# A change to a kernel

A Trainium2 kernel in raw Bass. Each change is traced through the code before it is run; then its result is given, and at the end why.

## The inputs

From the reference program:

~~~python
kernel_name = 'mk_conv_seq_d4_conv_nchw16_77a9bd'
~~~

The reference program's inputs, by name, type and shape:

~~~text
x: float32 [4, 16, 512, 512]
L0_conv_pos_w: float32 [16, 1, 3, 3]
L0_conv_pos_b: float32 [16]
L0_conv_alpha1: float32 [1, 1, 16]
L0_conv_beta1: float32 [1, 1, 16]
L0_conv_color1: float32 [16, 16]
L0_conv_qkv_w: float32 [48, 16]
L0_conv_qkv_b: float32 [48]
L0_conv_proj_w: float32 [16, 16]
L0_conv_proj_b: float32 [16]
L0_conv_alpha2: float32 [1, 1, 16]
L0_conv_beta2: float32 [1, 1, 16]
L0_conv_color2: float32 [16, 16]
L0_conv_fc1_w: float32 [64, 16]
L0_conv_fc1_b: float32 [64]
L0_conv_fc2_w: float32 [16, 64]
L0_conv_fc2_b: float32 [16]
L1_conv_w1: float32 [16, 16, 3, 3]
L1_conv_b1: float32 [16]
L1_conv_w2: float32 [16, 16, 3, 3]
L1_conv_b2: float32 [16]
L2_conv_w1: float32 [16, 16, 3, 3]
L2_conv_b1: float32 [16]
L2_conv_w2: float32 [16, 16, 3, 3]
L2_conv_b2: float32 [16]
L3_conv_w1: float32 [16, 16, 3, 3]
L3_conv_b1: float32 [16]
L3_conv_w2: float32 [16, 16, 3, 3]
L3_conv_b2: float32 [16]
~~~

## The kernel

This version passes the check below. Parts that the changes do not touch are left out, as marked.

~~~python
from contextlib import ExitStack
import concourse.bass as bass
from concourse import mybir
F32 = mybir.dt.float32
F16 = mybir.dt.float16
ACT = mybir.ActivationFunctionType
ALU = mybir.AluOpType
AX = mybir.AxisListType
P = 128
C = 16
R = 8
TAPS = 3
IMAGES, H, W = 4, 512, 512
BPI = H // R
NB = 4
GROUPS = IMAGES * BPI // NB
GPI = BPI // NB
PB = IMAGES * (BPI + 1) + 1
WP = W + 2
EDGE = TAPS * 2 * C
UNROLL = 4
LAG = 2
def padded(g):
    return g * NB + g // GPI
def clear_borders(nc, tiles, cleared):
    for tile in tiles:
        for c0 in (0, W):
            nc.gpsimd.memset(tile[:, :, c0:c0 + 2], 0.0).then_inc(cleared, 1)
def load_edges(q, tile, above, below, g, done):
    for tap in range(TAPS):
        for t, src, skip in ((0, above, 0), (1, below, 2)):
            p0 = (tap * 2 + t) * C
            q.dma_start(tile[p0:p0 + C, :, TAPS - 1 - tap:TAPS - 1 - tap + W],
                        src[:, bass.ds(padded(g) + skip, NB), :]).then_inc(done, 16)
EDGE_LOADS = 2 * TAPS
def convolve(nc, out, taps, x, edge, edge_wait):
    for tap in range(TAPS):
        for wpart, part in PRODUCTS:
            for n in range(NB):
                nc.tensor.matmul(out[n][:, :], taps[:, wpart, tap, :], x[:, part, n, tap:tap + W],
                                 start=(tap == 0 and wpart == part == 0), stop=False)
    edge_wait()
    for i, (wpart, part) in enumerate(PRODUCTS):
        for n in range(NB):
            last = nc.tensor.matmul(out[n][:, :], taps[0:EDGE, wpart, TAPS, :], edge[:, part, n, 1:1 + W],
                                    start=False, stop=(i == len(PRODUCTS) - 1))
    return last
PRODUCTS = ((0, 0), (0, 1), (1, 0))
def split_taps(nc, dve, taps, parts, done, done_before):
    nc.vector.tensor_copy(parts[:, 0, :, :], taps[:, :, :]).then_inc(done, 1)
    dve.wait_ge(done, done_before + 1)
    nc.vector.tensor_tensor(parts[:, 1, :, :], taps[:, :, :], parts[:, 0, :, :], ALU.subtract).then_inc(done, 1)
def within(t, first, end):
    return not isinstance(t, int) or first <= t < end
def steps(eng, body, last_step):
    for t in range(UNROLL):
        body(t, t, t // 2)
    rounds = GROUPS // UNROLL
    with eng.Fori(1, rounds) as k:
        for u in range(UNROLL):
            body(k * UNROLL + u, u, k * (UNROLL // 2) + u // 2)
    for t in range(GROUPS, last_step + 1):
        body(t, t % UNROLL, t // 2)
def zero_borders(nc, padded_tensors, edge_tensors, edge_parts):
    with ExitStack() as ctx:
        zeros = ctx.enter_context(nc.sbuf_tensor("zeros", [P, IMAGES + 1, W], F32))
        zeros16 = ctx.enter_context(nc.sbuf_tensor("zeros16", [C, IMAGES + 1, W], F16))
        zeroed = ctx.enter_context(nc.semaphore("zeroed"))
        stored = ctx.enter_context(nc.semaphore("borders_stored"))
        block = ctx.enter_context(nc.Block())
        @block.vector
        def _(dve):
            nc.vector.memset(zeros[:, :, :], 0.0).then_inc(zeroed, 1)
            nc.vector.memset(zeros16[:, :, :], 0.0).then_inc(zeroed, 1)
        @block.sync
        def _(sp):
            sp.wait_ge(zeroed, 2)
            n = 0
            for t in padded_tensors:
                sp.dma_start(t.rearrange("b p x -> p b x")[:, ::BPI + 1, :], zeros[:, :, :]).then_inc(stored, 16)
                n += 1
            for e, zero in [(e, zeros) for e in edge_tensors] + [(e[part], zeros16) for e in edge_parts for part in range(2)]:
                for which in range(2):
                    sp.dma_start(e[which].rearrange("b c x -> c b x")[:, ::BPI + 1, :],
                                 zero[0:C, :, :]).then_inc(stored, 16)
                    n += 1
            sp.wait_ge(stored, 16 * n)
def position_conv(nc, x, taps_d, center_d, bias_d, edges, y):
    with ExitStack() as ctx:
        sb = lambda name, shape, dt=F32: ctx.enter_context(nc.sbuf_tensor(name, shape, dt))
        sem = lambda name: ctx.enter_context(nc.semaphore(name))
        taps = sb("pos_taps", [P, TAPS + 1, P])
        center = sb("pos_center", [P, P])
        bias = sb("pos_bias", [P, 1])
        xt = [sb(f"pos_x{s}", [P, NB, WP]) for s in range(UNROLL)]
        et = [sb(f"pos_edge{s}", [EDGE, NB, WP]) for s in range(2)]
        taps_parts = sb("pos_taps_parts", [P, 2, TAPS + 1, P], F16)
        x_parts = [sb(f"pos_x_parts{s}", [P, 2, NB, WP], F16) for s in range(2)]
        edge_parts = [sb(f"pos_edge_parts{s}", [EDGE, 2, NB, WP], F16) for s in range(2)]
        yt = [sb(f"pos_y{s}", [P, NB, W]) for s in range(2)]
        ps = [[ctx.enter_context(nc.psum_tensor(f"pos_ps{s}_{n}", [P, W], F32)) for n in range(NB)] for s in range(2)]
        weights_in, weights_ready, cleared, edges_made = sem("p_win"), sem("p_wready"), sem("p_clear"), sem("p_edges")
        x_in = [sem(f"p_x_in{s}") for s in range(UNROLL)]
        e_in = [sem(f"p_e_in{s}") for s in range(2)]
        high, low = sem("p_high"), sem("p_low")
        conv_done, y_ready = sem("p_conv"), sem("p_y")
        y_out = [sem(f"p_y_out{s}") for s in range(2)]
        block = ctx.enter_context(nc.Block())
        @block.sync
        def _(sp):
            sp.dma_start(taps[:, :, :], taps_d).then_inc(weights_in, 16)
            sp.dma_start(center[:, :], center_d).then_inc(weights_in, 16)
            sp.dma_start(bias[:, :], bias_d).then_inc(weights_in, 16)
            for which, row in ((0, 0), (1, R - 1)):
                for b in range(IMAGES):
                    at = b * (BPI + 1) + 1
                    sp.dma_start(edges[which, at:at + BPI].rearrange("i c w -> i c w"),
                                 x[b].rearrange("c (i r) w -> r i c w", r=R)[row]).then_inc(edges_made, 16)
            sp.wait_ge(cleared, 2 * (UNROLL + 2))
            def load(t, s, half):
                if isinstance(t, int) and t >= GROUPS:
                    return
                if not isinstance(t, int) or t >= UNROLL:
                    sp.wait_ge(low, 2 * (t - UNROLL + 1))
                for r in range(R):
                    src = x.rearrange("b c h w -> c b (h w)")
                    off = (t % GPI) * (NB * R * W)
                    win = src[:, t // GPI, bass.ds(off, NB * R * W)]
                    win = win.rearrange("c (n r w) -> r c n w", r=R, w=W)[r]
                    sp.dma_start(xt[s][r * C:(r + 1) * C, :, 1:1 + W], win).then_inc(x_in[s], 16)
                if isinstance(t, int) and t == 0:
                    sp.wait_ge(edges_made, 16 * 2 * IMAGES)
                if within(t, 2, GROUPS):
                    sp.wait_ge(low, 2 * (t - 1))
                load_edges(sp, et[s % 2], edges[1].rearrange("b c w -> c b w"),
                           edges[0].rearrange("b c w -> c b w"), t, e_in[s % 2])
            steps(sp, load, GROUPS - 1)
        @block.gpsimd
        def _(pool):
            clear_borders(nc, xt + et, cleared)
            def store(t, s, half):
                pool.wait_ge(y_ready, (t + 1))
                for r in range(R):
                    dst = y.rearrange("b (c r) w -> r c b w", r=R)[r][:, bass.ds(padded(t) + 1, NB), :]
                    pool.dma_start(dst, yt[s % 2][r * C:(r + 1) * C, :, :]).then_inc(y_out[s % 2], 16)
            steps(pool, store, GROUPS - 1)
            for s in range(2):
                pool.wait_ge(y_out[s], 16 * R * GROUPS // 2)
        @block.vector
        def _(dve):
            dve.wait_ge(weights_in, 48)
            nc.vector.tensor_tensor(taps[:, 1, :], taps[:, 1, :], center[:, :], ALU.add).then_inc(weights_ready, 1)
            dve.wait_ge(weights_ready, 1)
            split_taps(nc, dve, taps, taps_parts, weights_ready, 1)
            def lows(t, s, half):
                for i, (src, parts) in enumerate(((xt[s], x_parts[s % 2]), (et[s % 2], edge_parts[s % 2]))):
                    dve.wait_ge(high, 2 * t + i + 1)
                    nc.vector.tensor_tensor(parts[:, 1, :, :], src[:, :, :], parts[:, 0, :, :], ALU.subtract).then_inc(low, 1)
            steps(dve, lows, GROUPS - 1)
        @block.tensor
        def _(pe):
            pe.wait_ge(weights_ready, 3)
            def conv(t, s, half):
                pe.wait_ge(low, 2 * t + 1)
                if not isinstance(t, int) or t >= 2:
                    pe.wait_ge(y_ready, t - 1)
                convolve(nc, ps[s % 2], taps_parts, x_parts[s % 2], edge_parts[s % 2],
                         lambda: pe.wait_ge(low, 2 * t + 2)).then_inc(conv_done, 1)
            steps(pe, conv, GROUPS - 1)
        @block.scalar
        def _(act):
            act.wait_ge(weights_in, 48)
            def evacuate(t, s, half):
                if within(t, 0, GROUPS):
                    act.wait_ge(x_in[s], (t // UNROLL + 1) * 16 * R)
                    if within(t, 2, GROUPS):
                        act.wait_ge(conv_done, t - 1)
                    nc.scalar.copy(x_parts[s % 2][:, 0, :, :], xt[s][:, :, :]).then_inc(high, 1)
                    act.wait_ge(e_in[s % 2], (half + 1) * 16 * EDGE_LOADS)
                    nc.scalar.copy(edge_parts[s % 2][:, 0, :, :], et[s % 2][:, :, :]).then_inc(high, 1)
                if within(t, 1, GROUPS + 1):
                    gs = (s - 1) % 2
                    act.wait_ge(conv_done, t)
                    if within(t, 3, GROUPS + 1):
                        act.wait_ge(y_out[gs], (half - (1 - s % 2)) * 16 * R)
                    for n in range(NB):
                        last = nc.scalar.activation(yt[gs][:, n, :], ps[gs][n][:, :], ACT.Identity, bias=bias[:, 0:1])
                    last.then_inc(y_ready, 1)
            steps(act, evacuate, GROUPS)
def residual_pair(nc, name, taps1_d, taps2_d, b1_d, b2_d, src, src_rows_inner, dst, dst_image, h_edges):
    with ExitStack() as ctx:
        sb = lambda what, shape, dt=F32: ctx.enter_context(nc.sbuf_tensor(f"{name}_{what}", shape, dt))
        sem = lambda what: ctx.enter_context(nc.semaphore(f"{name}_{what}"))
        taps1, taps2 = sb("taps1", [P, TAPS + 1, P]), sb("taps2", [P, TAPS + 1, P])
        parts1, parts2 = (sb(f"taps_parts{i}", [P, 2, TAPS + 1, P], F16) for i in range(2))
        b1, b2 = sb("b1", [P, 1]), sb("b2", [P, 1])
        xt = [sb(f"x{s}", [P, NB, WP]) for s in range(UNROLL)]
        x_parts = [sb(f"x_parts{s}", [P, 2, NB, WP], F16) for s in range(2)]
        xe = [sb(f"x_edge{s}", [EDGE, NB, WP]) for s in range(2)]
        xe_parts = [sb(f"x_edge_parts{s}", [EDGE, 2, NB, WP], F16) for s in range(2)]
        hidden = [sb(f"hidden{s}", [P, NB, W]) for s in range(2)]
        h_parts = [sb(f"h_parts{s}", [P, 2, NB, WP], F16) for s in range(UNROLL)]
        he_parts = [sb(f"h_edge_parts{s}", [EDGE, 2, NB, WP], F16) for s in range(2)]
        yt = [sb(f"y{s}", [P, NB, W]) for s in range(2)]
        ps1 = [ctx.enter_context(nc.psum_tensor(f"{name}_ps1_{n}", [P, W], F32)) for n in range(NB)]
        ps2 = [ctx.enter_context(nc.psum_tensor(f"{name}_ps2_{n}", [P, W], F32)) for n in range(NB)]
        weights_in, cleared = sem("weights_in"), sem("cleared")
        x_in, xe_in = [sem(f"x_in{s}") for s in range(UNROLL)], [sem(f"xe_in{s}") for s in range(2)]
        x_high, x_low, taps_split = sem("x_high"), sem("x_low"), sem("taps_split")
        h_high, h_low = sem("h_high"), sem("h_low")
        he_in = [sem(f"he_in{s}") for s in range(2)]
        conv1_done, h_ready, h_edges_out = sem("conv1_done"), sem("h_ready"), sem("h_edges_out")
        conv2_done, y_ready = sem("conv2_done"), sem("y_ready")
        y_out = [sem(f"y_out{s}") for s in range(2)]
        CLEARED = 2 * (UNROLL + 2 + 2 * UNROLL + 2 * 2)
        x_loads = R if src_rows_inner else 1
        y_stores = R if dst_image else 1
        block = ctx.enter_context(nc.Block())
        @block.sync
        def _(sp):
            for tile, d in ((taps1[:, :, :], taps1_d), (taps2[:, :, :], taps2_d), (b1[:, :], b1_d), (b2[:, :], b2_d)):
                sp.dma_start(tile, d).then_inc(weights_in, 16)
            sp.wait_ge(cleared, CLEARED)
            if src_rows_inner:
                above, below = (src.rearrange("b (c r) w -> r c b w", r=R)[r] for r in (R - 1, 0))
            else:
                above, below = (src.rearrange("b (r c) w -> r c b w", r=R)[r] for r in (R - 1, 0))
            def load(t, s, half):
                if within(t, 0, GROUPS):
                    if within(t, UNROLL, GROUPS):
                        sp.wait_ge(y_ready, t - UNROLL + 1)
                    blocks = bass.ds(padded(t) + 1, NB)
                    if src_rows_inner:
                        for r in range(R):
                            sp.dma_start(xt[s][r * C:(r + 1) * C, :, 1:1 + W],
                                         src.rearrange("b (c r) w -> r c b w", r=R)[r][:, blocks, :]).then_inc(x_in[s], 16)
                    else:
                        sp.dma_start(xt[s][:, :, 1:1 + W], src[blocks].rearrange("b p w -> p b w")).then_inc(x_in[s], 16)
                    if within(t, 2, GROUPS):
                        sp.wait_ge(x_low, 2 * (t - 1))
                    load_edges(sp, xe[s % 2], above, below, t, xe_in[s % 2])
                if within(t, LAG, GROUPS + LAG):
                    sp.wait_ge(h_edges_out, 64 * min(t, GROUPS) if isinstance(t, int) else 64 * t)
                    if within(t, LAG + 2, GROUPS + LAG):
                        sp.wait_ge(conv2_done, t - LAG - 1)
                    for part in range(2):
                        load_edges(sp, he_parts[s % 2][:, part, :, :], h_edges[part, 1].rearrange("b c w -> c b w"),
                                   h_edges[part, 0].rearrange("b c w -> c b w"), t - LAG, he_in[s % 2])
            steps(sp, load, GROUPS + LAG - 1)
        @block.gpsimd
        def _(pool):
            clear_borders(nc, xt + xe + [t[:, part, :, :] for t in h_parts + he_parts for part in range(2)], cleared)
            pool.wait_ge(cleared, CLEARED)
            def move(t, s, half):
                if within(t, 0, GROUPS):
                    pool.wait_ge(h_low, t + 1)
                    for part in range(2):
                        for which, p0 in ((0, 0), (1, P - C)):
                            pool.dma_start(h_edges[part, which].rearrange("b c w -> c b w")[:, bass.ds(padded(t) + 1, NB), :],
                                           h_parts[s][p0:p0 + C, part, :, 1:1 + W]).then_inc(h_edges_out, 16)
                if within(t, 3, GROUPS + 3):
                    g, gs = t - 3, (s - 3) % 2
                    pool.wait_ge(y_ready, t - 2)
                    if dst_image:
                        image = dst.rearrange("b c h w -> c b (h w)")[:, g // GPI, bass.ds(g % GPI * (NB * R * W), NB * R * W)]
                        image = image.rearrange("c (n r w) -> r c n w", r=R, w=W)
                        for r in range(R):
                            pool.dma_start(image[r], yt[gs][r * C:(r + 1) * C, :, :]).then_inc(y_out[gs], 16)
                    else:
                        pool.dma_start(dst[bass.ds(padded(g) + 1, NB)].rearrange("b p w -> p b w"),
                                       yt[gs][:, :, :]).then_inc(y_out[gs], 16)
            steps(pool, move, GROUPS + 2)
            for s in range(2):
                pool.wait_ge(y_out[s], 16 * y_stores * GROUPS // 2)
        @block.tensor
        def _(pe):
            pe.wait_ge(taps_split, 4)
            def conv(t, s, half):
                if within(t, 0, GROUPS):
                    pe.wait_ge(x_low, 2 * t + 1)
                    if within(t, 1, GROUPS):
                        pe.wait_ge(h_ready, t)
                    convolve(nc, ps1, parts1, x_parts[s % 2], xe_parts[s % 2],
                             lambda: pe.wait_ge(x_low, 2 * t + 2)).then_inc(conv1_done, 1)
                if within(t, LAG, GROUPS + LAG):
                    gs = (s - LAG) % UNROLL
                    pe.wait_ge(h_low, t - LAG + 1)
                    if within(t, LAG + 1, GROUPS + LAG):
                        pe.wait_ge(y_ready, t - LAG)
                    convolve(nc, ps2, parts2, h_parts[gs], he_parts[gs % 2],
                             lambda: pe.wait_ge(he_in[gs % 2], half * 2 * 16 * EDGE_LOADS)).then_inc(conv2_done, 1)
            steps(pe, conv, GROUPS + LAG - 1)
        @block.scalar
        def _(act):
            act.wait_ge(weights_in, 64)
            act.wait_ge(cleared, CLEARED)
            def highs(t, s, half):
                if within(t, 0, GROUPS):
                    act.wait_ge(x_in[s], (t // UNROLL + 1) * 16 * x_loads)
                    if within(t, 2, GROUPS):
                        act.wait_ge(conv1_done, t - 1)
                    nc.scalar.copy(x_parts[s % 2][:, 0, :, :], xt[s][:, :, :]).then_inc(x_high, 1)
                    act.wait_ge(xe_in[s % 2], (half + 1) * 16 * EDGE_LOADS)
                    nc.scalar.copy(xe_parts[s % 2][:, 0, :, :], xe[s % 2][:, :, :]).then_inc(x_high, 1)
                if within(t, 1, GROUPS + 1):
                    gs = (s - 1) % UNROLL
                    act.wait_ge(conv1_done, t)
                    if within(t, 3, GROUPS + 1):
                        act.wait_ge(h_low, t - 2)
                    for n in range(NB):
                        last = nc.scalar.activation(hidden[gs % 2][:, n, :], ps1[n][:, :], ACT.Relu, bias=b1[:, 0:1])
                    last.then_inc(h_ready, 1)
                    act.wait_ge(h_ready, t)
                    if within(t, UNROLL + 1, GROUPS + 1):
                        act.wait_ge(conv2_done, t - UNROLL)
                        act.wait_ge(h_edges_out, 64 * (t - UNROLL))
                    nc.scalar.copy(h_parts[gs][:, 0, :, 1:1 + W], hidden[gs % 2][:, :, :]).then_inc(h_high, 1)
            steps(act, highs, GROUPS)
        @block.vector
        def _(dve):
            dve.wait_ge(weights_in, 64)
            dve.wait_ge(cleared, CLEARED)
            split_taps(nc, dve, taps1, parts1, taps_split, 0)
            split_taps(nc, dve, taps2, parts2, taps_split, 2)
            def residual(t, s, half):
                if within(t, 0, GROUPS):
                    for i, (whole, parts) in enumerate(((xt[s], x_parts[s % 2]), (xe[s % 2], xe_parts[s % 2]))):
                        dve.wait_ge(x_high, 2 * t + i + 1)
                        nc.vector.tensor_tensor(parts[:, 1, :, :], whole[:, :, :], parts[:, 0, :, :],
                                                ALU.subtract).then_inc(x_low, 1)
                if within(t, 1, GROUPS + 1):
                    gs = (s - 1) % UNROLL
                    dve.wait_ge(h_high, t)
                    nc.vector.tensor_tensor(h_parts[gs][:, 1, :, 1:1 + W], hidden[gs % 2][:, :, :],
                                            h_parts[gs][:, 0, :, 1:1 + W], ALU.subtract).then_inc(h_low, 1)
                if not within(t, LAG, GROUPS + LAG):
                    return
                gs = (s - LAG) % UNROLL
                dve.wait_ge(conv2_done, t - LAG + 1)
                if within(t, LAG + 2, GROUPS + LAG):
                    dve.wait_ge(y_out[gs % 2], (half - 1) * 16 * y_stores)
                for n in range(NB):
                    last = nc.vector.scalar_tensor_tensor(yt[gs % 2][:, n, :], ps2[n][:, :], b2[:, 0:1],
                                                          xt[gs][:, n, 1:1 + W], ALU.add, ALU.add)
                last.then_inc(y_ready, 1)
            steps(dve, residual, GROUPS + LAG - 1)
SB = P // C
WS = 8
TOK = WS * WS
PAIRS = SB // 2
UW = 128
WIN = UW // WS
UPS = W // UW
UNITS = IMAGES * BPI // SB * UPS
HALF = 512
HALVES = 2
HW_ = UW // HALVES
WPH = WIN // HALVES
HEADS, HD = 2, C // 2
HID = 64
VC = C + HEADS
PARTS = 3
KROWS = PARTS * 2 * C
TOPS = PAIRS * HEADS
TOP_SCALE = 1024.0
BF16 = mybir.dt.bfloat16
def attention_mlp(nc, w_d, x, y):
    with ExitStack() as ctx:
        sb = lambda name, shape, dt=F32: ctx.enter_context(nc.sbuf_tensor("at_" + name, shape, dt))
        sem = lambda name: ctx.enter_context(nc.semaphore("at_" + name))
        bank = lambda name: ctx.enter_context(nc.psum_tensor("at_ps_" + name, [P, 512], F32))
# ... lines 372 to 376 left out
        bproj, by = sb("bproj", [P, 1]), sb("by", [P, 1])
        scratch = sb("scratch", [P, PAIRS, P])
        xt = [sb(f"x{s}", [P, R, UW]) for s in range(2)]
# ... lines 380 to 394 left out
        yt = [sb(f"y{s}", [P, R, UW]) for s in range(2)]
        with ExitStack() as c2:
            sem2 = lambda name: c2.enter_context(nc.semaphore("prep_" + name))
# ... lines 398 to 400 left out
            def _(sp):
                for name, d in w_d.items():
                    sp.dma_start(w[name][tuple(slice(None) for _ in d.shape)], d).then_inc(loaded, 16)
            @block.gpsimd
            def _(pool):
                nc.gpsimd.memset(ones[:, :], 1.0)
            @block.vector
            def _(dve):
                dve.wait_ge(loaded, 16 * len(w_d))
                nc.vector.tensor_copy(eye16[:, :], w["eye"][:, :])
                for t in ks:
                    for p in range(PAIRS):
                        nc.vector.tensor_copy(
                            t[KROWS:, p, :, :].rearrange("k w (h n) -> k w h n", h=HEADS),
                            w["top_rows"][KROWS:KROWS + TOPS, p, :].unsqueeze(1).unsqueeze(3).to_broadcast(
                                [TOPS, WIN, HEADS, TOK]))
                cols = w["cols"]
                for i in range(3):
                    nc.vector.tensor_scalar(scratch[:, i, :], w["qkv"][:, i, :], cols[:, 0:1],
                                            HD ** -0.5 if i == 0 else 1.0, ALU.mult, ALU.mult).then_inc(scaled, 1)
                dve.wait_ge(product, 1)
                nc.vector.tensor_copy(wqkv[:, :, :], misc[0][:, 0:3 * P].rearrange("p (i c) -> p i c", i=3)).then_inc(copied, 1)
                nc.vector.tensor_tensor(bqkv[:, :], misc[1][:, 0:3], cols[:, 4:7], ALU.add).then_inc(copied, 1)
                dve.wait_ge(copied, 2)
                nc.vector.tensor_scalar(bqkv[:, 0:1], bqkv[:, 0:1], HD ** -0.5, None, ALU.mult).then_inc(copied, 1)
                for p in range(PAIRS):
                    nc.vector.tensor_scalar(scratch[:, p, :], w["fc1"][:, p, :], cols[:, 2:3], None, ALU.mult).then_inc(scaled, 1)
                dve.wait_ge(product, 2)
                nc.vector.tensor_copy(w1[:, :, :], misc[0][:, :].rearrange("p (i c) -> p i c", i=PAIRS)).then_inc(copied, 1)
                nc.vector.tensor_tensor(bproj[:, :], misc[1][:, 3:4], cols[:, 7:8], ALU.add).then_inc(copied, 1)
                dve.wait_ge(copied, 5)
                nc.vector.tensor_tensor(by[:, :], bproj[:, :], cols[:, 9:10], ALU.add).then_inc(copied, 1)
                dve.wait_ge(product, 3)
                nc.vector.tensor_tensor(b1[:, :], misc[1][:, 4:5], cols[:, 8:9], ALU.add).then_inc(copied, 1)
            @block.tensor
            def _(pe):
                pe.wait_ge(loaded, 16 * len(w_d))
                cols = w["cols"]
                for i in range(3):
                    nc.tensor.matmul(misc[1][:, i:i + 1], w["qkv"][:, i, :], cols[:, 1:2], start=True, stop=True)
                pe.wait_ge(scaled, 3)
                for i in range(3):
                    last = nc.tensor.matmul(misc[0][:, i * P:(i + 1) * P], w["color1"][:, :], scratch[:, i, :], start=True, stop=True)
                last.then_inc(product, 1)
                pe.wait_ge(copied, 3)
                pe.wait_ge(scaled, 3 + PAIRS)
                for a in range(2):
                    nc.tensor.matmul(misc[1][:, 3:4], w["proj"][:, a, :], bqkv[:, 2:3], start=(a == 0), stop=(a == 1))
                for p in range(PAIRS):
                    last = nc.tensor.matmul(misc[0][:, p * P:(p + 1) * P], w["color2"][:, :], scratch[:, p, :], start=True, stop=True)
                last.then_inc(product, 1)
                pe.wait_ge(copied, 5)
                nc.tensor.matmul(misc[1][:, 4:5], w["fc1"][:, 0, :], cols[:, 3:4], start=True, stop=False)
                nc.tensor.matmul(misc[1][:, 4:5], w1[:, 0, :], bproj[:, 0:1], start=False, stop=True).then_inc(product, 1)
        x_copied, placed_ready = sem("x_copied"), sem("placed_ready")
        x_in = [sem(f"x_in{s}") for s in range(2)]
# ... lines 457 to 462 left out
        z_ready, fc1_done, hid_ready, fc2_done, y_ready = (sem(n) for n in ("z_ready", "fc1_done", "hid_ready", "fc2_done", "y_ready"))
        y_out = [sem(f"y_out{s}") for s in range(2)]
        block = ctx.enter_context(nc.Block())
        QK_MOVES = PARTS * PAIRS * 2
        LAST = UNITS + 1
# ... lines 468 to 470 left out
        def unit_at(sup, quarter):
            return lambda t: t[bass.ds(sup * SB + sup // (BPI // SB) + 1, SB)].rearrange(
                "b (c r) w -> (b c) r w", r=R)[:, :, bass.ds(quarter * UW, UW)]
        def run(eng, body, lag=0):
            for u in range(4):
                v = max(u - lag, 0)
                body(u, u % 2, unit_at(v // UPS, v % UPS))
            with eng.Fori(2, UNITS // 2) as k:
                m = k - lag // 2
                for s in range(2):
                    body(k * 2 + s, s, unit_at(m // 2, m % 2 * 2 + s))
            for u in range(UNITS, LAST + 1):
                v = u - lag
                body(u, u % 2, unit_at(v // UPS, v % UPS))
        @block.sync
        def _(sp):
            def move(u, s, window):
                if not has_in(u):
                    return
                if within(u, 2, UNITS):
                    sp.wait_ge(z_ready, HALVES * (u - 1))
                sp.dma_start(xt[s][:, :, :], window(x)).then_inc(x_in[s], 16)
                if within(u, 2, UNITS):
                    sp.wait_ge(t_done, WIN * (u - 1))
                for which, src, dst in ((1, k_headed, ks[s]), (0, q_sided, qs[s])):
                    sp.wait_ge(placed_ready, 8 * u + 8 - 4 * which)
                    for part in range(PARTS):
                        low = int(part == 1 + which)
                        for p in range(PAIRS):
                            stack = dst[part * 2 * C:(part + 1) * 2 * C, p]
                            sp.dma_start(stack.rearrange("k w n -> k (w n)") if which else stack,
                                         src[p * 2 * C:(p + 1) * 2 * C, low, :, :, :].rearrange("p w a n -> p (w a n)"))\
                                .then_inc(qk_in[s], 16)
            run(sp, move)
        @block.gpsimd
        def _(pool):
            def store(u, s, window):
                if has_in(u):
                    pool.wait_ge(x_in[s], (u // 2 + 1) * 16)
                    if within(u, 1, UNITS):
                        pool.wait_ge(v_done, 4 * u)
                    for h in range(HEADS):
                        nc.gpsimd.tensor_tensor(x_twice[:, :, h, :].rearrange("p w (r x) -> p w r x", x=WS),
                                                xt[s][:, :, :].rearrange("p r (w x) -> p w r x", x=WS),
                                                ones[:, :].unsqueeze(2).unsqueeze(3).to_broadcast([P, WIN, R, WS]),
                                                ALU.mult).then_inc(x_copied, 1)
                if has_mlp(u):
                    pool.wait_ge(y_ready, HALVES * (u - 1))
                    pool.dma_start(window(y), yt[s][:, :, :]).then_inc(y_out[s], 16)
            run(pool, store, lag=2)
            for s in range(2):
                pool.wait_ge(y_out[s], 16 * UNITS // 2)
        def columns(t, half):
            return t[:, :, half * HW_:(half + 1) * HW_]
        def by_window(t, half):
            return columns(t, half).rearrange("p r (w x) -> p w r x", x=WS)
        SLICES = WIN + 6
        PROJ, FC1, FC2, QK, V = {1: (0, 1)}, 2, {4: 0, 5: 1}, {6: 0, 7: 1, 8: 2, 9: 3}, {10: 0, 12: 1, 14: 2, 16: 3}
        PLACE = {8: (1, 0), 9: (1, 1), 10: (0, 0), 11: (0, 1)}
        qk_job = lambda q: (q % 2, 1 - q // 2)
        FC1_JOBS = HALVES * PAIRS
        NORMALIZED = WIN // 2
# ... lines 533 to 633 left out
            def step(u, s, _):
                for i in range(SLICES):
                    if has_att(u):
                        attend(u, s, i)
                    if has_mlp(u):
                        mlp(u, s, i)
                    if has_in(u):
                        project(u, s, i)
            run(pe, step)
        @block.scalar
        def _(act):
            def attend(u, s, i):
                b = u - 1
                if 1 <= i < WIN + 1:
                    j = i - 1
                    act.wait_ge(top_turned, WIN * b + j + 1)
                    nc.scalar.activation(qs[1 - s][KROWS:, :, j * P:(j + 1) * P],
                                         scores[j % 2][KROWS:KROWS + TOPS, 0:P].unsqueeze(1).to_broadcast([TOPS, PAIRS, P]),
                                         ACT.Copy, scale=1 / TOP_SCALE).then_inc(top_placed, 1)
                if 2 <= i < WIN + 2:
                    j = i - 2
                    act.wait_ge(t_done, WIN * b + j + 1)
                    if within(u, 2, UNITS + 1) or j >= 3:
                        act.wait_ge(pv_done, WIN * b + j - 2)
                    nc.scalar.activation(probs[j % 3][:, :], scores_t[j % 2][:, :], ACT.Exp).then_inc(probs_ready, 1)
            def step(u, s, _):
                for i in range(SLICES):
                    if has_att(u):
                        attend(u, s, i)
                    for j in range(FC1_JOBS if i == FC1 and has_mlp(u) else 0):
                        act.wait_ge(fc1_done, FC1_JOBS * (u - 2) + j + 1)
                        if within(u, 3, UNITS + 2) and j % PAIRS == 0:
                            act.wait_ge(fc2_done, HALVES * (u - 3) + j // PAIRS + 1)
                        nc.scalar.activation(hid[:, j // PAIRS, j % PAIRS, :], misc[j % 2][:, :], ACT.Gelu,
                                             bias=b1[:, 0:1]).then_inc(hid_ready, 1)
                    if i in QK and has_in(u):
                        half, which = qk_job(QK[i])
                        act.wait_ge(qk_done, 4 * u + QK[i] + 1)
                        if QK[i] == 0 and within(u, 1, UNITS):
                            act.wait_ge(placed_ready, 8 * u)
                        nc.scalar.activation(qk_split[:, 2 * which, half * HALF:(half + 1) * HALF], misc[QK[i] % 2][:, :],
                                             ACT.Identity, bias=bqkv[:, which:which + 1]).then_inc(qk_high, 1)
            run(act, step)
        @block.vector
        def _(dve):
            def mlp(u, s, i):
                c = u - 2
                for half in PROJ.get(i, ()):
                    dve.wait_ge(projected, HALVES * c + half + 1)
                    if within(u, 3, UNITS + 2) and half == 0:
                        dve.wait_ge(y_ready, HALVES * c)
                    nc.vector.tensor_tensor(
                        z[:, half, :].rearrange("p (r w x) -> p r w x", r=R, x=WS),
                        misc[half][:, :].rearrange("p (w r x) -> p r w x", r=R, x=WS),
                        columns(xt[s], half).rearrange("p r (w x) -> p r w x", x=WS), ALU.add).then_inc(z_ready, 1)
                if i in FC2:
                    half = FC2[i]
                    if half == 0 and within(u, 4, UNITS + 2):
                        dve.wait_ge(y_out[s], (8 * (u - s) - 16) if not isinstance(u, int) else 16 * (u // 2 - 1))
                    dve.wait_ge(fc2_done, HALVES * c + half + 1)
                    nc.vector.scalar_tensor_tensor(
                        columns(yt[s], half), misc[half][:, :].rearrange("p (r x) -> p r x", r=R), by[:, 0:1],
                        z[:, half, :].rearrange("p (r x) -> p r x", r=R), ALU.add, ALU.add).then_inc(y_ready, 1)
            def project(u, s, i):
                if i in QK:
# ... lines 699 to 702 left out
                    nc.vector.scalar_tensor_tensor(low, misc[QK[i] % 2][:, :], bqkv[:, which:which + 1], high,
                                                   ALU.add, ALU.subtract).then_inc(qk_parted, 1)
                if i in PLACE:
                    which, part = PLACE[i]
                    dst, marks = ((q_sided, w["sides"]), (k_headed, w["key_heads"]))[which]
                    dve.wait_ge(qk_parted, 4 * u + 4 - 2 * which)
                    if part == 0 and within(u, 2, UNITS):
                        dve.wait_ge(qk_in[1 - s], 8 * QK_MOVES * (u - s) + s * 16 * QK_MOVES if not isinstance(u, int)
                                    else 16 * QK_MOVES * ((u + 1) // 2))
                    elif part == 0 and u == 1:
                        dve.wait_ge(qk_in[0], 16 * QK_MOVES)
                    for copy in range(2):
                        nc.vector.tensor_scalar(dst[:, part, :, copy, :],
                                                qk_split[:, 2 * which + part, :].rearrange("p (w n) -> p w n", n=TOK),
                                                marks[:, copy:copy + 1], None, ALU.mult).then_inc(placed_ready, 1)
                if i in V:
                    dve.wait_ge(v_done, 4 * u + V[i] + 1)
# ... lines 720 to 745 left out
            def step(u, s, _):
                for i in range(SLICES):
                    if has_att(u):
                        attend(u, s, i)
                    if has_mlp(u):
                        mlp(u, s, i)
                    if has_in(u):
                        project(u, s, i)
            run(dve, step)
def program(nc, x, pos_taps, eye, pos_b, taps, conv_b, color1, qkv, proj, color2, fc1, fc2, cols, head_mask, sides,
            key_heads, top_rows, out):
    dram = lambda name, shape, dt=F32: nc.dram_tensor(name, shape, dt, kind="Internal").ap()
    y = [dram(f"y{i}", [PB, P, W]) for i in range(4)]
    edges_x = dram("edges_x", [2, PB, C, W])
    h_edges = [dram(f"edges_h{i}", [2, 2, PB, C, W], F16) for i in range(3)]
    zero_borders(nc, y, [edges_x], h_edges)
    position_conv(nc, x, pos_taps, eye, pos_b, edges_x, y[0])
    attention_mlp(nc, dict(color1=color1, qkv=qkv, proj=proj, color2=color2, fc1=fc1, fc2=fc2, cols=cols,
                           head_mask=head_mask, sides=sides, key_heads=key_heads, top_rows=top_rows, eye=eye),
                  y[0], y[1])
    for i in range(3):
        residual_pair(nc, f"layer{i + 1}", taps[2 * i], taps[2 * i + 1], conv_b[2 * i], conv_b[2 * i + 1],
                      y[i + 1], i == 0, out if i == 2 else y[i + 2], i == 2, h_edges[i])
_ORDER = ["x", "pos_taps", "eye", "pos_b", "taps", "conv_b", "color1", "qkv", "proj", "color2", "fc1", "fc2", "cols",
          "head_mask", "sides", "key_heads", "top_rows"]
def kernel(**inputs):
# ... lines 772 to 791 left out
    arrays = {"x": np.ascontiguousarray(a["x"]), "pos_taps": banded(depthwise), "eye": np.eye(P, dtype=np.float32),
              "pos_b": np.tile(a["L0_conv_pos_b"], R).reshape(P, 1),
              "taps": np.stack([banded(a[f"L{i}_conv_w{j}"]) for i in (1, 2, 3) for j in (1, 2)]),
              "conv_b": np.stack([np.tile(a[f"L{i}_conv_b{j}"], R).reshape(P, 1) for i in (1, 2, 3) for j in (1, 2)])}
    def diagonal(m, blocks=range(SB)):
        t = np.zeros((P, P), np.float32)
        for g in blocks:
            t[g * C:(g + 1) * C, g * C:(g + 1) * C] = m
        return t
# ... lines 801 to 808 left out
    column = lambda v: np.tile(v.reshape(-1), P // v.size)
# ... lines 810 to 815 left out
    arrays.update(
# ... lines 817 to 820 left out
        sides=np.repeat(np.tile(np.eye(2, dtype=np.float32), (PAIRS, 1)), C, axis=0),
        key_heads=np.repeat(np.tile(np.eye(HEADS, dtype=np.float32), (SB, 1)), HD, axis=0), top_rows=top_rows,
# ... lines 823 to 826 left out
    args = [nc.dram_tensor("in_" + k, arrays[k].shape, _mybir.dt.from_np(arrays[k].dtype), kind="ExternalInput").ap()
            for k in _ORDER]
    args.append(nc.dram_tensor("out", (IMAGES, C, H, W), F32, kind="ExternalOutput").ap())
# ... lines 830 to 833 left out
~~~

## The check

Each version is built for the chip and then run in the instruction-level simulator with its race detector on. The run must end, and the outputs must be finite and agree with the reference within bounds. A version can fail by a data race, a semaphore race, a deadlock, NaN or inf, wrong values, a read of memory that it has not written, or a refusal by the build. The simulator fills memory that was never written with NaN and refuses most reads of bytes that still belong to an earlier tile.

## Change 1, to the kernel above

~~~diff
--- before.py
+++ after.py
@@ -26,23 +26,26 @@
     for tile in tiles:
         for c0 in (0, W):
             nc.gpsimd.memset(tile[:, :, c0:c0 + 2], 0.0).then_inc(cleared, 1)
-def load_edges(q, tile, above, below, g, done):
+def load_edges(q, tile, above, below, g, done, parts=False):
     for tap in range(TAPS):
         for t, src, skip in ((0, above, 0), (1, below, 2)):
             p0 = (tap * 2 + t) * C
-            q.dma_start(tile[p0:p0 + C, :, TAPS - 1 - tap:TAPS - 1 - tap + W],
-                        src[:, bass.ds(padded(g) + skip, NB), :]).then_inc(done, 16)
+            blocks, x = bass.ds(padded(g) + skip, NB), slice(TAPS - 1 - tap, TAPS - 1 - tap + W)
+            if parts:
+                q.dma_start(tile[p0:p0 + C, :, :, x], src[:, blocks, :, :]).then_inc(done, 16)
+            else:
+                q.dma_start(tile[p0:p0 + C, :, x], src[:, blocks, :]).then_inc(done, 16)
 EDGE_LOADS = 2 * TAPS
 def convolve(nc, out, taps, x, edge, edge_wait):
     for tap in range(TAPS):
         for wpart, part in PRODUCTS:
             for n in range(NB):
-                nc.tensor.matmul(out[n][:, :], taps[:, wpart, tap, :], x[:, part, n, tap:tap + W],
+                nc.tensor.matmul(out[n][:, :], taps[:, wpart, tap, :], x[:, n, part, tap:tap + W],
                                  start=(tap == 0 and wpart == part == 0), stop=False)
     edge_wait()
     for i, (wpart, part) in enumerate(PRODUCTS):
         for n in range(NB):
-            last = nc.tensor.matmul(out[n][:, :], taps[0:EDGE, wpart, TAPS, :], edge[:, part, n, 1:1 + W],
+            last = nc.tensor.matmul(out[n][:, :], taps[0:EDGE, wpart, TAPS, :], edge[:, n, part, 1:1 + W],
                                     start=False, stop=(i == len(PRODUCTS) - 1))
     return last
 PRODUCTS = ((0, 0), (0, 1), (1, 0))
@@ -79,7 +82,7 @@
             for t in padded_tensors:
                 sp.dma_start(t.rearrange("b p x -> p b x")[:, ::BPI + 1, :], zeros[:, :, :]).then_inc(stored, 16)
                 n += 1
-            for e, zero in [(e, zeros) for e in edge_tensors] + [(e[part], zeros16) for e in edge_parts for part in range(2)]:
+            for e, zero in [(e, zeros) for e in edge_tensors] + [(e[:, :, part], zeros16) for e in edge_parts for part in range(2)]:
                 for which in range(2):
                     sp.dma_start(e[which].rearrange("b c x -> c b x")[:, ::BPI + 1, :],
                                  zero[0:C, :, :]).then_inc(stored, 16)
@@ -95,8 +98,8 @@
         xt = [sb(f"pos_x{s}", [P, NB, WP]) for s in range(UNROLL)]
         et = [sb(f"pos_edge{s}", [EDGE, NB, WP]) for s in range(2)]
         taps_parts = sb("pos_taps_parts", [P, 2, TAPS + 1, P], F16)
-        x_parts = [sb(f"pos_x_parts{s}", [P, 2, NB, WP], F16) for s in range(2)]
-        edge_parts = [sb(f"pos_edge_parts{s}", [EDGE, 2, NB, WP], F16) for s in range(2)]
+        x_parts = [sb(f"pos_x_parts{s}", [P, NB, 2, WP], F16) for s in range(2)]
+        edge_parts = [sb(f"pos_edge_parts{s}", [EDGE, NB, 2, WP], F16) for s in range(2)]
         yt = [sb(f"pos_y{s}", [P, NB, W]) for s in range(2)]
         ps = [[ctx.enter_context(nc.psum_tensor(f"pos_ps{s}_{n}", [P, W], F32)) for n in range(NB)] for s in range(2)]
         weights_in, weights_ready, cleared, edges_made = sem("p_win"), sem("p_wready"), sem("p_clear"), sem("p_edges")
@@ -155,7 +158,7 @@
             def lows(t, s, half):
                 for i, (src, parts) in enumerate(((xt[s], x_parts[s % 2]), (et[s % 2], edge_parts[s % 2]))):
                     dve.wait_ge(high, 2 * t + i + 1)
-                    nc.vector.tensor_tensor(parts[:, 1, :, :], src[:, :, :], parts[:, 0, :, :], ALU.subtract).then_inc(low, 1)
+                    nc.vector.tensor_tensor(parts[:, :, 1, :], src[:, :, :], parts[:, :, 0, :], ALU.subtract).then_inc(low, 1)
             steps(dve, lows, GROUPS - 1)
         @block.tensor
         def _(pe):
@@ -175,9 +178,9 @@
                     act.wait_ge(x_in[s], (t // UNROLL + 1) * 16 * R)
                     if within(t, 2, GROUPS):
                         act.wait_ge(conv_done, t - 1)
-                    nc.scalar.copy(x_parts[s % 2][:, 0, :, :], xt[s][:, :, :]).then_inc(high, 1)
+                    nc.scalar.copy(x_parts[s % 2][:, :, 0, :], xt[s][:, :, :]).then_inc(high, 1)
                     act.wait_ge(e_in[s % 2], (half + 1) * 16 * EDGE_LOADS)
-                    nc.scalar.copy(edge_parts[s % 2][:, 0, :, :], et[s % 2][:, :, :]).then_inc(high, 1)
+                    nc.scalar.copy(edge_parts[s % 2][:, :, 0, :], et[s % 2][:, :, :]).then_inc(high, 1)
                 if within(t, 1, GROUPS + 1):
                     gs = (s - 1) % 2
                     act.wait_ge(conv_done, t)
@@ -195,12 +198,12 @@
         parts1, parts2 = (sb(f"taps_parts{i}", [P, 2, TAPS + 1, P], F16) for i in range(2))
         b1, b2 = sb("b1", [P, 1]), sb("b2", [P, 1])
         xt = [sb(f"x{s}", [P, NB, WP]) for s in range(UNROLL)]
-        x_parts = [sb(f"x_parts{s}", [P, 2, NB, WP], F16) for s in range(2)]
+        x_parts = [sb(f"x_parts{s}", [P, NB, 2, WP], F16) for s in range(2)]
         xe = [sb(f"x_edge{s}", [EDGE, NB, WP]) for s in range(2)]
-        xe_parts = [sb(f"x_edge_parts{s}", [EDGE, 2, NB, WP], F16) for s in range(2)]
+        xe_parts = [sb(f"x_edge_parts{s}", [EDGE, NB, 2, WP], F16) for s in range(2)]
         hidden = [sb(f"hidden{s}", [P, NB, W]) for s in range(2)]
-        h_parts = [sb(f"h_parts{s}", [P, 2, NB, WP], F16) for s in range(UNROLL)]
-        he_parts = [sb(f"h_edge_parts{s}", [EDGE, 2, NB, WP], F16) for s in range(2)]
+        h_parts = [sb(f"h_parts{s}", [P, NB, 2, WP], F16) for s in range(UNROLL)]
+        he_parts = [sb(f"h_edge_parts{s}", [EDGE, NB, 2, WP], F16) for s in range(2)]
         yt = [sb(f"y{s}", [P, NB, W]) for s in range(2)]
         ps1 = [ctx.enter_context(nc.psum_tensor(f"{name}_ps1_{n}", [P, W], F32)) for n in range(NB)]
         ps2 = [ctx.enter_context(nc.psum_tensor(f"{name}_ps2_{n}", [P, W], F32)) for n in range(NB)]
@@ -240,24 +243,22 @@
                         sp.wait_ge(x_low, 2 * (t - 1))
                     load_edges(sp, xe[s % 2], above, below, t, xe_in[s % 2])
                 if within(t, LAG, GROUPS + LAG):
-                    sp.wait_ge(h_edges_out, 64 * min(t, GROUPS) if isinstance(t, int) else 64 * t)
+                    sp.wait_ge(h_edges_out, 32 * min(t, GROUPS) if isinstance(t, int) else 32 * t)
                     if within(t, LAG + 2, GROUPS + LAG):
                         sp.wait_ge(conv2_done, t - LAG - 1)
-                    for part in range(2):
-                        load_edges(sp, he_parts[s % 2][:, part, :, :], h_edges[part, 1].rearrange("b c w -> c b w"),
-                                   h_edges[part, 0].rearrange("b c w -> c b w"), t - LAG, he_in[s % 2])
+                    load_edges(sp, he_parts[s % 2], h_edges[1].rearrange("b a c w -> c b a w"),
+                               h_edges[0].rearrange("b a c w -> c b a w"), t - LAG, he_in[s % 2], parts=True)
             steps(sp, load, GROUPS + LAG - 1)
         @block.gpsimd
         def _(pool):
-            clear_borders(nc, xt + xe + [t[:, part, :, :] for t in h_parts + he_parts for part in range(2)], cleared)
+            clear_borders(nc, xt + xe + [t[:, :, part, :] for t in h_parts + he_parts for part in range(2)], cleared)
             pool.wait_ge(cleared, CLEARED)
             def move(t, s, half):
                 if within(t, 0, GROUPS):
                     pool.wait_ge(h_low, t + 1)
-                    for part in range(2):
-                        for which, p0 in ((0, 0), (1, P - C)):
-                            pool.dma_start(h_edges[part, which].rearrange("b c w -> c b w")[:, bass.ds(padded(t) + 1, NB), :],
-                                           h_parts[s][p0:p0 + C, part, :, 1:1 + W]).then_inc(h_edges_out, 16)
+                    for which, p0 in ((0, 0), (1, P - C)):
+                        pool.dma_start(h_edges[which].rearrange("b a c w -> c b a w")[:, bass.ds(padded(t) + 1, NB), :, :],
+                                       h_parts[s][p0:p0 + C, :, :, 1:1 + W]).then_inc(h_edges_out, 16)
                 if within(t, 3, GROUPS + 3):
                     g, gs = t - 3, (s - 3) % 2
                     pool.wait_ge(y_ready, t - 2)
@@ -288,20 +289,13 @@
                     if within(t, LAG + 1, GROUPS + LAG):
                         pe.wait_ge(y_ready, t - LAG)
                     convolve(nc, ps2, parts2, h_parts[gs], he_parts[gs % 2],
-                             lambda: pe.wait_ge(he_in[gs % 2], half * 2 * 16 * EDGE_LOADS)).then_inc(conv2_done, 1)
+                             lambda: pe.wait_ge(he_in[gs % 2], half * 16 * EDGE_LOADS)).then_inc(conv2_done, 1)
             steps(pe, conv, GROUPS + LAG - 1)
         @block.scalar
         def _(act):
             act.wait_ge(weights_in, 64)
             act.wait_ge(cleared, CLEARED)
             def highs(t, s, half):
-                if within(t, 0, GROUPS):
-                    act.wait_ge(x_in[s], (t // UNROLL + 1) * 16 * x_loads)
-                    if within(t, 2, GROUPS):
-                        act.wait_ge(conv1_done, t - 1)
-                    nc.scalar.copy(x_parts[s % 2][:, 0, :, :], xt[s][:, :, :]).then_inc(x_high, 1)
-                    act.wait_ge(xe_in[s % 2], (half + 1) * 16 * EDGE_LOADS)
-                    nc.scalar.copy(xe_parts[s % 2][:, 0, :, :], xe[s % 2][:, :, :]).then_inc(x_high, 1)
                 if within(t, 1, GROUPS + 1):
                     gs = (s - 1) % UNROLL
                     act.wait_ge(conv1_done, t)
@@ -313,8 +307,15 @@
                     act.wait_ge(h_ready, t)
                     if within(t, UNROLL + 1, GROUPS + 1):
                         act.wait_ge(conv2_done, t - UNROLL)
-                        act.wait_ge(h_edges_out, 64 * (t - UNROLL))
-                    nc.scalar.copy(h_parts[gs][:, 0, :, 1:1 + W], hidden[gs % 2][:, :, :]).then_inc(h_high, 1)
+                        act.wait_ge(h_edges_out, 32 * (t - UNROLL))
+                    nc.scalar.copy(h_parts[gs][:, :, 0, 1:1 + W], hidden[gs % 2][:, :, :]).then_inc(h_high, 1)
+                if within(t, 0, GROUPS):
+                    act.wait_ge(x_in[s], (t // UNROLL + 1) * 16 * x_loads)
+                    if within(t, 2, GROUPS):
+                        act.wait_ge(conv1_done, t - 1)
+                    nc.scalar.copy(x_parts[s % 2][:, :, 0, :], xt[s][:, :, :]).then_inc(x_high, 1)
+                    act.wait_ge(xe_in[s % 2], (half + 1) * 16 * EDGE_LOADS)
+                    nc.scalar.copy(xe_parts[s % 2][:, :, 0, :], xe[s % 2][:, :, :]).then_inc(x_high, 1)
             steps(act, highs, GROUPS)
         @block.vector
         def _(dve):
@@ -323,27 +324,26 @@
             split_taps(nc, dve, taps1, parts1, taps_split, 0)
             split_taps(nc, dve, taps2, parts2, taps_split, 2)
             def residual(t, s, half):
+                if within(t, 1, GROUPS + 1):
+                    gs = (s - 1) % UNROLL
+                    dve.wait_ge(h_high, t)
+                    nc.vector.tensor_tensor(h_parts[gs][:, :, 1, 1:1 + W], hidden[gs % 2][:, :, :],
+                                            h_parts[gs][:, :, 0, 1:1 + W], ALU.subtract).then_inc(h_low, 1)
                 if within(t, 0, GROUPS):
                     for i, (whole, parts) in enumerate(((xt[s], x_parts[s % 2]), (xe[s % 2], xe_parts[s % 2]))):
                         dve.wait_ge(x_high, 2 * t + i + 1)
-                        nc.vector.tensor_tensor(parts[:, 1, :, :], whole[:, :, :], parts[:, 0, :, :],
+                        nc.vector.tensor_tensor(parts[:, :, 1, :], whole[:, :, :], parts[:, :, 0, :],
                                                 ALU.subtract).then_inc(x_low, 1)
-                if within(t, 1, GROUPS + 1):
-                    gs = (s - 1) % UNROLL
-                    dve.wait_ge(h_high, t)
-                    nc.vector.tensor_tensor(h_parts[gs][:, 1, :, 1:1 + W], hidden[gs % 2][:, :, :],
-                                            h_parts[gs][:, 0, :, 1:1 + W], ALU.subtract).then_inc(h_low, 1)
-                if not within(t, LAG, GROUPS + LAG):
-                    return
-                gs = (s - LAG) % UNROLL
-                dve.wait_ge(conv2_done, t - LAG + 1)
-                if within(t, LAG + 2, GROUPS + LAG):
-                    dve.wait_ge(y_out[gs % 2], (half - 1) * 16 * y_stores)
-                for n in range(NB):
-                    last = nc.vector.scalar_tensor_tensor(yt[gs % 2][:, n, :], ps2[n][:, :], b2[:, 0:1],
-                                                          xt[gs][:, n, 1:1 + W], ALU.add, ALU.add)
-                last.then_inc(y_ready, 1)
-            steps(dve, residual, GROUPS + LAG - 1)
+                if within(t, LAG + 1, GROUPS + LAG + 1):
+                    gs = (s - LAG - 1) % UNROLL
+                    dve.wait_ge(conv2_done, t - LAG)
+                    if within(t, LAG + 3, GROUPS + LAG + 1):
+                        dve.wait_ge(y_out[gs % 2], (half - 2 + s % 2) * 16 * y_stores)
+                    for n in range(NB):
+                        last = nc.vector.scalar_tensor_tensor(yt[gs % 2][:, n, :], ps2[n][:, :], b2[:, 0:1],
+                                                              xt[gs][:, n, 1:1 + W], ALU.add, ALU.add)
+                    last.then_inc(y_ready, 1)
+            steps(dve, residual, GROUPS + LAG)
 SB = P // C
 WS = 8
 TOK = WS * WS
@@ -757,7 +757,7 @@
     dram = lambda name, shape, dt=F32: nc.dram_tensor(name, shape, dt, kind="Internal").ap()
     y = [dram(f"y{i}", [PB, P, W]) for i in range(4)]
     edges_x = dram("edges_x", [2, PB, C, W])
-    h_edges = [dram(f"edges_h{i}", [2, 2, PB, C, W], F16) for i in range(3)]
+    h_edges = [dram(f"edges_h{i}", [2, PB, 2, C, W], F16) for i in range(3)]
     zero_borders(nc, y, [edges_x], h_edges)
     position_conv(nc, x, pos_taps, eye, pos_b, edges_x, y[0])
     attention_mlp(nc, dict(color1=color1, qkv=qkv, proj=proj, color2=color2, fc1=fc1, fc2=fc2, cols=cols,
~~~

### Trace

1. The diff, hunk by hunk.
- `load_edges` gains `parts`; with it, one 4-D DMA moves both halves.
- `convolve` indexes `x[:, n, part, ...]` and `edge[:, n, part, ...]`.
- `zero_borders` takes `e[:, :, part]`.
- `x_parts`, `edge_parts`, `xe_parts`, `h_parts` and `he_parts` go from `[.., 2, NB, WP]` to `[.., NB, 2, WP]`, with the writes in `lows`, `evacuate`, `highs`, `residual` following.
- `h_edges` in DRAM becomes `[2, PB, 2, C, W]`.
- `move` issues 2 edge DMAs per group, not 4; waits on `h_edges_out` go from 64 to 32 per group; `he_in` goes from 2·96 to 96 per group.
- `highs` does relu/hidden before the x copies. `residual` does the hidden low first, then the x lows, then the output for group t-3 instead of t-2, with one more step.

2. Do all users of the new layout agree? PE reads `x[:, n, part, tap:tap + W]`. ScalarE writes `[:, :, 0, :]`, VectorE writes `[:, :, 1, :]` in full or 1:513 of the hidden tiles. Borders come from `t[:, :, part, :]` over `h_parts + he_parts`: each tile is cleared at 0:2 and 512:514, and the count stays 2·(6+8+4)=36=`CLEARED`. Every byte that PE reads has a writer. Sizes are the same products, so no space changes.

3. DRAM indices. `h_edges[which]` is `[PB,2,C,W]`, rearranged to c b a w. The store source `h_parts[s][p0:p0+C, :, :, 1:513]` is 16×4×2×512, as is the destination. The load destination is `tile[p0:p0+C, :, :, x]`, the same shape. Partitions come from dim 0 alone on the SBUF side. In DRAM, b step 2·C·W and a step C·W collapse to one step; the last dim is contiguous. `e[:, :, part][which]` is `[PB,C,W]`; `::65` over 261 gives 5, matching `zeros16[0:C]` (5 rows). All agree.

4. `he_in` counts. PE at step t handles g=t-2, waiting `half * 96`. t=2: half=1, one group in slot 0, 96. t=7: g=5, slot 1 holds groups 1,3,5, half=3, 288. The next load into that slot, at `load(t+2)`, waits `conv2_done` t-1, which comes after this PE wait. The count is exact.

5. Output shifted by one. At t, g=t-3 and `gs = (s-3)%4`. The needed stores in the slot number g//2. t=5: g=2, half=2, s=1: 2-2+1=1. t=6: g=3, half=3, s=2: 1. t=4 in the loop: half 2, s 0: wait for 0. t=66: g=63, half 33, s%2=0: 31=63//2. `xt[gs]` is refilled at `load(t+1)`, which waits `y_ready` t-2, so group t-3 has been read. `ps2` is rewritten by PE step t after `y_ready` t-2, again group t-3. Slots hold.

6. Could the reordering deadlock? PE step t: conv1(t) needs `x_low` 2t+2 from residual(t)'s middle part; conv2(t-2) needs `h_low` t-1 and `y_ready` t-2, the latter from residual(t)'s end, which needs conv2 of t-3, PE step t-1. residual(t)'s start needs `h_high` t, from conv1 of t-1. SP step t needs `y_ready` t-3 from residual(t-1), then `h_edges_out` 32t from move(t-1), which needs `h_low` t. Each need points to an earlier item. At the tail, residual(66) needs conv2_done 64 from PE step 65; move(66) needs `y_ready` 64. No cycle.

7. Hidden buffers. ScalarE step t writes `hidden[(t-1)%2]` after `h_low` t-2, i.e. after group t-3 was subtracted. `h_parts[gs]` is rewritten after `conv2_done` t-4 (group t-5) and `h_edges_out` 32(t-4). These cover the old readers, provided the latter count means groups 0..t-5 have completed. By then conv2(t-5) implies SP passed its own wait at `load(t-3)` for 32(t-3), so it rests on that wait's soundness.

8. Is SP's `sp.wait_ge(h_edges_out, 32 * t)` met only by groups 0..t-1? It must mean exactly that: he group t-2 reads the first block of group t-1. All edge stores share one semaphore, issued by `pool.dma_start`. The question is whether move(t), whose stores add to it, can be issued while SP still waits at load(t).
Before the change: move(t) waits `h_low` t+1, from residual(t+1). VectorE first finished residual(t), whose output waited `conv2_done` t-1, i.e. conv2(t-2), which waited on `he_in` from load(t), issued after SP's wait. So group t's stores always came after that wait.

9. After the change, the same chain: `h_low` t+1 is the first act of residual(t+1); residual(t) ended with `dve.wait_ge(conv2_done, t - LAG)` = t-2, conv2(t-3), fed by load(t-1). That stops one SP step short. Other ways to the wait at load(t):
- ScalarE step t+1: `conv1_done` t+1, `h_low` t-1, `conv2_done` t-3, `h_edges_out` 32(t-3). None reaches it.
- PE conv1(t): `x_low` 2t+2 and `h_ready` t. x and xe of group t are issued by SP in load(t) before the `h_edges_out` wait. PE step t-1 held conv2(t-3) only.
- Pool: move(t-1) issued its edge stores and waited `y_ready` t-3, group t-4.
Nothing orders move(t) behind SP's wait, nor behind completion of move(t-1)'s stores.

10. With numbers, t=10. SP waits for 320. Groups 0..8 gave 288 (SP passed 288 at load(9)). Group 9's two stores are in flight, 32 to come. residual(10) finishes its output on conv2(7), residual(11) gives `h_low` 11, and move(10) issues two stores adding up to 32. 320 can be made of, say, 16 from group 9 and 16 from group 10. The Trainium skill's DMA page says that two DMAs in flight sharing one semaphore can pass the wait before the earlier one has landed, and that DMAs issued from one engine are not ordered. The x lows and conv1(10) normally lie between, so values would usually be right; order is still not given.

11. How far ahead? `h_low` 12 needs residual(11)'s output, conv2(8), he from load(10). So only one group overlaps, but one suffices. At t=2, move(2) needs `h_low` 3; residual(2) has no output part at all, so group 2's stores may also mix into the wait for 64.

12. Other semaphores: `x_in`, `xe_in`, `he_in`, `y_out` are per slot with reuse behind a consumer. `h_low`, `y_ready`, `x_low`, `conv*_done` each have one in-order engine. Position conv keeps its waits. The left-out `attend`, `mlp` and `project` lines are untouched.

13. Weighing: layout, counts and slots close. The remaining fault is the wait on `h_edges_out`, which the later output step left reachable by group t's increments; a detector working on order rather than timing should report it in the first residual pair. The doubt is whether it treats same-queue stores as ordered. The forecast is a semaphore race, with a possible data race on `h_edges` behind it.

Verdict before the run: it fails with a semaphore race (chance of passing: 24 in 100).

### Result

The version failed with a semaphore race.

~~~text
SemaphoreRace: Pool (I-7264) increments semaphore 167:layer1_h_edges_out from 64 to 80 and is not ordered after SP (I-6777)'s wait for it >= 64, which can be met by Pool (I-7258) (incremented it to 16), Pool (I-7259) (incremented it to 32), Pool (I-7261) (incremented it to 48), Pool (I-7262) (incremented it to 64) and also by Pool (I-7259) (incremented it to 32), Pool (I-7261) (incremented it to 48), Pool (I-7262) (incremented it to 64) and this update: on hardware the wait may pass after either.
~~~

## Trying a fix

Steps 9 to 11 found it. SP's wait for 64 on `layer1_h_edges_out` is at `load(2)`; Pool's I-7264 is the first store of `move(2)`. Restoring completion order in `move`, before that store, keeps the later output step and covers ScalarE's waits too.

~~~diff
--- before.py
+++ after.py
@@ -257,4 +257,6 @@
                 if within(t, 0, GROUPS):
                     pool.wait_ge(h_low, t + 1)
+                    if within(t, 1, GROUPS):
+                        pool.wait_ge(h_edges_out, 32 * t)
                     for which, p0 in ((0, 0), (1, P - C)):
                         pool.dma_start(h_edges[which].rearrange("b a c w -> c b a w")[:, bass.ds(padded(t) + 1, NB), :, :],
~~~

Group t adds its increments only after Pool has seen all 32·t earlier ones, so they are ordered after everything that SP's wait counts. ScalarE's smaller counts are covered likewise. Pool waits only for stores it has already issued, so no cycle arises, and no count or space changes. The remaining risk is a second fault hidden by the first; slots, layout and the shifted output waits recount correctly. Chance of passing: 90 in 100.

The patched version passed the check.

The run bears out the repair: the check accepts group t's increments once Pool has waited for the earlier ones. The patched version was not run on a chip. The patch cures the fault, because no edge store can add to the count until all edge stores of earlier groups have landed. It gives up the overlap between edge stores of successive groups, and Pool's later output stores queue behind the same wait. No other printed place needs mending.

## Why change 1 failed

The rule is in the message, and the Trainium skill's DMA page agrees: DMAs in flight that share a semaphore can satisfy a wait before the earlier one lands, and one queue gives no completion order. A chip could therefore load stale `h_edges` rows; how often is not run.

Before the change two things protected these lines. One was the output part that step 8 names. The other was the x-first order: `highs(t+1)` and `residual(t+1)` handled the x of group t+1 first, which `load(t+1)` issues after SP's wait.

The trace in hindsight. The forecast was right. Step 9 decided it, showing that the chain to `h_low` t+1 stops at `load(t-1)`. Step 11 named the very case reported, group 2's stores mixing into "the wait for 64". Steps 8 and 13 are incomplete: they name only the output part as the lost guard, while the x-first order in `highs` and `residual` also held `move(t)` behind SP's wait for every group but the last, so both guards had to go for the reported failure at `move(2)`. The result settles step 13's doubt: same-queue Pool stores are not taken as ordered. The possible data race on `h_edges` was not reported separately; in the patched version the wait for 32·t can be met only by the stores of groups 0 to t-1. No deciding step rested on left-out lines.

To carry over. When work is reordered or delayed by a step in a pipeline whose DMAs of successive groups share one semaphore, recheck that the next group's DMA is issued only after each wait on the earlier groups' count, or after the earlier DMAs have completed. List every wait, including those of moved x copies, that used to hold it back.
